# A change to a kernel

A Trainium2 kernel in raw Bass. Each change is traced through the code before it is run; then its result is given, and at the end why.

## The inputs

From the reference program:

~~~python
kernel_name = 'mk_adaln_ffn_d2_seqx_r4_b8ac17'
~~~

The reference program's inputs, by name, type and shape:

~~~text
x: float32 [32, 64, 512]
itok_B_1_198: int32 [32]
itok_B_0_7: int32 [32]
fside_8xS_0: float32 [8, 64]
L0_cond_weights: float32 [200, 64, 64]
L0_ffn_W_r: float32 [8, 512]
L0_ffn_b_r: float32 [8]
L0_ffn_W1: float32 [2048, 512]
L0_ffn_b1: float32 [2048]
L0_ffn_W2: float32 [512, 2048]
L0_ffn_b2: float32 [512]
L0_ffn_A1: float32 [8, 8, 512]
L0_ffn_B1: float32 [8, 2048, 8]
L0_ffn_A2: float32 [8, 8, 2048]
L0_ffn_B2: float32 [8, 512, 8]
L1_cond_weights: float32 [8, 64, 64]
L1_ffn_gate_w: float32 [512, 8]
L1_ffn_w_gate: float32 [8, 512, 352]
L1_ffn_w_up: float32 [8, 512, 352]
L1_ffn_w_down: float32 [8, 352, 512]
L1_ffn_sw_gate: float32 [512, 704]
L1_ffn_sw_up: float32 [512, 704]
L1_ffn_sw_down: float32 [704, 512]
~~~

## The kernel

This version passes the check below. Parts that the changes do not touch are left out, as marked.

~~~python
from contextlib import ExitStack
import concourse.bass as bass
from concourse import mybir
F32 = mybir.dt.float32
F32R = mybir.dt.float32r
BF16 = mybir.dt.bfloat16
I32 = mybir.dt.int32
ALU = mybir.AluOpType
ACT = mybir.ActivationFunctionType
AX = mybir.AxisListType
P = 128
D = 512
DC = D // P
SEQ = 64
E = 8
SUP = 512
TPS = SUP // P
LORA_SCALE = 2.0
def adaln_ffn(nc, x, itok0, itok1, side, cond0, router0, router0_b, w1b, b1, b2, b2s,
              cond1, gate1, wgu1, wdn1, sgu1, sdn1, out):
    N = x.shape[0]
    J = N // P
    NS = N // SUP
    FT = w1b.shape[0]
    ER = router0.shape[1] - E
    assert ER % E == 0
    STEPS = NS * FT
    H1 = wdn1.shape[1]
    HC = -(-H1 // P)
    HP = sdn1.shape[0]
    SH = -(-HP // P)
    FULL = HP // P
    HALF = P // 2
    assert HP - FULL * P == HALF and SH == FULL + 1
    SLOT_TILES = 2 * J + E - 1
    ETAB = SLOT_TILES + 1
    WINDOW = 5
    assert STEPS == 4 * J
    WT = (DC + 1) * P + ER
    WROW = w1b.shape[2]
    UR = ER + 2 * E
    KEEP = FT // 2
    assert WROW == WT + D and SUP == D and NS == 4 and KEEP == 2 * DC
    scr = lambda name, shape, dt=F32: nc.dram_tensor(name, shape, dt, kind="Internal").ap()
# ... lines 45 to 47 left out
    w1s_d = scr("w1s_d", (FT, P, 2 * WT))
# ... lines 49 to 51 left out
    with ExitStack() as top:
        def sem(name):
            return top.enter_context(nc.semaphore(name))
        def tensors(stack):
            return lambda name, shape, dt=F32: stack.enter_context(nc.sbuf_tensor(name, shape, dt))
        psum = lambda name, shape, dt=F32: top.enter_context(nc.psum_tensor(name, shape, dt))
        ps_h = psum("ps_h", [P, 2, SUP])
        ps_y = psum("ps_y", [P, TPS, D])
        ps_u = psum("ps_u", [P, 2, SUP])
        sb = tensors(top)
# ... lines 62 to 73 left out
        sb = tensors(l0)
        w2_hi = sb("w2_hi", [P, FT, D], F32R)
        w2_lo = sb("w2_lo", [P, FT, D], F32R)
        z_base = sb("z_base", [P, 2, SUP], F32R)
        z_step = sb("z_step", [P, 2, SUP], F32R)
# ... lines 79 to 81 left out
        xt_hi, xt_lo = zip(*[[sb(f"xt_{half}{u}", [P, DC, SUP], F32R) for half in ("hi", "lo")]
                             for u in range(2)])
# ... lines 84 to 94 left out
        zf = [sb(f"zf{u}", [P, SUP]) for u in range(2)]
        wb = sb("wb", [P, 2, SUP])
        prep = ExitStack()
        sb = tensors(prep)
# ... lines 99 to 111 left out
        mexp_rest = [sb(f"mexp_rest{k}", [P, J - TPS, P], BF16) for k in range(2)]
        prep.close()
        mainp = ExitStack()
        sb = tensors(mainp)
        h0 = [sb(f"h0{u}", [P, SUP]) for u in range(2)]
        h1 = [sb(f"h1{u}", [P, SUP]) for u in range(2)]
        g_hi = [sb(f"g_hi{u}", [P, SUP], F32R) for u in range(2)]
        g_lo = [sb(f"g_lo{u}", [P, SUP], F32R) for u in range(2)]
        g1_hi = [sb(f"g1_hi{u}", [P, SUP], F32R) for u in range(2)]
        g1_lo = [sb(f"g1_lo{u}", [P, SUP], F32R) for u in range(2)]
        xres = sb("xres", [P, TPS, D])
        zz = sb("zz", [P, SUP])
        zq = sb("zq", [P, SUP])
        z2_hi = sb("z2_hi", [P, SUP], F32R)
        z2_lo = sb("z2_lo", [P, SUP], F32R)
        mainp.close()
        l0.close()
        l1 = ExitStack()
        sb = tensors(l1)
        acc = sb("acc", [P, J, D])
        gate_raw = sb("gate_raw", [P, DC, E])
        gate_hl = sb("gate_hl", [P, DC, 2, E], F32R)
        lg1 = sb("lg1", [P, J, 2, E])
        q1 = {n: sb(f"q1_{n}", [P, J, E]) for n in ("l", "p", "q", "oh0", "oh1")}
        c1 = {n: sb(f"c1_{n}", [P, J]) for n in ("m", "s")}
        w1k = sb("w1k", [P, 2, J])
        pos_i = sb("pos_i", [P, 2, J], I32)
        cnt = [sb(f"cnt{u}", [P, J, E]) for u in range(2)]
        rank = sb("rank", [P, J, E])
        mask16 = sb("mask16", [P, J, E], BF16)
        ex = {n: sb(f"ex_{n}", [P, E]) for n in ("t", "a", "b")}
# ... lines 143 to 155 left out
        sb = tensors(shared)
# ... lines 157 to 174 left out
        sb = tensors(routed)
# ... lines 176 to 209 left out
        z_ok = sem("z_ok")
# ... lines 211 to 216 left out
        xt_lo_done = sem("xt_lo_done")
        xt_st = [sem(f"xt_st{u}") for u in range(2)]
        rch = sem("rch")
        r_max = sem("r_max")
        r_exp = sem("r_exp")
        w01_ok = sem("w01_ok")
        wt_sb = sem("wt_sb")
        wrow_st = sem("wrow_st")
        w2_hi_done = sem("w2_hi_done")
        w2_lo_done = sem("w2_lo_done")
        w1_in = [sem(f"w1_in{u}") for u in range(2)]
        w1_hi_done = sem("w1_hi_done")
        w1_lo_done = sem("w1_lo_done")
        w1_st = [sem(f"w1_st{u}") for u in range(2)]
        w1s_in = [sem(f"w1s_in{u}") for u in range(2)]
        xt_in = [sem(f"xt_in{u}") for u in range(2)]
        wb_in = [sem(f"wb_in{u}") for u in range(2)]
        xres_in = sem("xres_in")
        x1_st = sem("x1_st")
        a_done = sem("a_done")
        z_done = sem("z_done")
        h0_done = sem("h0_done")
        h1_done = sem("h1_done")
        gch = sem("gch")
        g_done = sem("g_done")
        g1_done = sem("g1_done")
        d_done = sem("d_done")
        z2_ok = sem("z2_ok")
        y_done = sem("y_done")
        y_read = sem("y_read")
        ech = sem("ech")
# ... lines 248 to 312 left out
        def opened(eng, *sems, by=1):
            for which in sems:
                eng.sem_inc(which, by)
        def leave(eng, which):
            eng.drain().then_inc(which, 1)
        def through(eng, which, count):
            leave(eng, which)
            eng.wait_ge(which, count)
        block = top.enter_context(nc.Block())
        G_OPS = 4
        XRES_AT, XT_AT = 3, 7
        ROWS_STEPS = 6
        ROUTE_AT = ROWS_STEPS - TPS - 1
        def rows_step_after_gate_up(s, q):
            k = q if s == 0 else q + TPS
            return (s + 1, k) if s + 1 < NS and k < ROWS_STEPS else None
        def rows_step_after_down(s, j):
            return (s + 2, j) if s + 2 < NS else None
        def xt_of(n):
            if n < 2:
                return xt_hi[n], xt_lo[n]
            kept = (w2_hi, w2_lo)[n - 2]
            return kept[:, KEEP:KEEP + DC, :], kept[:, KEEP + DC:FT, :]
        def lgt_at(n, j=0):
            return (n * TPS + j) * 2 * E
        def shared_tile(p):
            return (p - 1) % SH
        def shared_halves(n):
            raw = s_raw[n % 2]
            if n < DC:
                return sg_hi[:, n], sg_lo[:, n], raw[:]
            q = 2 * (n - DC)
            return tuple(t[:, q:q + 2, :].rearrange("p q n -> p (q n)") for t in (sd_hi, sd_lo)) + (raw[:, 0:2 * D],)
        def load_block(eng, n, j, h, landed):
            at = (n * TPS + j) * 2 + h
            b = eng.value_load(it_row[0][0:1, at:at + 1], min_val=0, max_val=cond0.shape[0] // SEQ - 1)
            eng.dma_start(bd[h * SEQ:(h + 1) * SEQ, n * TPS + j, h * SEQ:(h + 1) * SEQ],
                          cond0[bass.ds(b * SEQ, SEQ), :]).then_inc(landed, 16)
        def load_matrix(eng, dst, k, width, which, j, h):
            table = (cond0, cond1)[k]
            off = h * SEQ if width == P else 0
            b = eng.value_load(it_row[k][0:1, bass.ds(j * 2 + h, 1)], min_val=0, max_val=table.shape[0] // SEQ - 1)
            eng.dma_start(dst[h * SEQ:(h + 1) * SEQ, bass.ds(j, 1), off:off + SEQ]
                          .rearrange("p a n -> p (a n)"), table[bass.ds(b * SEQ, SEQ), :]).then_inc(which, 16)
            if k == 1:
                eng.dma_start(side_col[h * SEQ:(h + 1) * SEQ, bass.ds(j, 1)],
                              side[bass.ds(b * SEQ, SEQ), :]).then_inc(which, 16)
        @block.sync
        def _(sp):
# ... lines 362 to 364 left out
            def load_x(n):
                sp.dma_start(x_in[n % 2][:], x[n * SUP:(n + 1) * SUP, :].rearrange("(j p) n -> p j n", p=P))\
                    .then_inc(x_in_s[n % 2], 16)
            def load_bd(n):
                for j in range(TPS):
                    load_block(sp, n, j, 0, bd_in[n][0])
            def load_w1(i):
                sp.wait_ge(w1_lo_done, i + 1)
                if i >= 2:
                    sp.wait_ge(w2_lo_done, i - 1)
                sp.dma_start(w_raw[i % 2][:], w1b[i]).then_inc(w1_in[i % 2], 16)
            def load_weights(s):
                sp.dma_start(wb[:, s % 2, :],
                             wrow_d[s * TPS:(s + 1) * TPS, :].rearrange("(o j) p -> o (j p)", o=1)
                             .partition_broadcast(P)).then_inc(wb_in[s % 2], 16)
            def load_xt(s, n):
                half, src = ((xt_hi, xt_hi_d), (xt_lo, xt_lo_d))[n % 2]
                c = n // 2
                sp.dma_start(half[s % 2][:, c, :].bitcast(F32), src[s - 2][:, c * SUP:(c + 1) * SUP])\
                    .then_inc(xt_in[s % 2], 16)
            def load_xres(s, j):
                sp.dma_start(xres[:, j, :], x[s * SUP + j * P:s * SUP + (j + 1) * P, :]).then_inc(xres_in, 16)
# ... lines 387 to 395 left out
                load_x(n)
                load_bd(n)
            load_w1(1)
            for n in range(2, NS):
                sp.wait_ge(xt_lo_done, 4 + (n + 1) * DC)
                for half, dst in zip(xt_of(n), (xt_hi_d, xt_lo_d)):
                    sp.dma_start(dst[n - 2], half.rearrange("p c n -> p (c n)").bitcast(F32)).then_inc(xt_st[n % 2], 16)
                if n == 2:
                    sp.wait_ge(wt_sb, 1)
                    sp.dma_start(wrow_d[0:TPS, :], rho_t[0][:]).then_inc(wrow_st, 16)
                    sp.wait_ge(wrow_st, 16)
                    load_weights(0)
            def store_w1(f):
                sp.wait_ge(w1_lo_done, f + 3)
                sp.dma_start(w1s_d[f], w_hl[f % 2][:].bitcast(F32)).then_inc(w1_st[f % 2], 16)
            def load_w1s(i):
                u = i % 2
                if i < FT + 2:
                    sp.wait_ge(w1_st[u], 16 * (FT // 2))
                sp.wait_ge(d_done, i)
                sp.wait_ge(h1_done, i + 1)
                sp.dma_start(w_hl[u][:].bitcast(F32), w1s_d[i % FT]).then_inc(w1s_in[u], 16)
            def load_acc(n):
                sp.dma_start(acc[:, n * TPS:(n + 1) * TPS, :],
                             x1_d[n * SUP:(n + 1) * SUP, :].rearrange("(j p) n -> p j n", p=P)).then_inc(acc_in[n], 16)
            def store_x1(s):
                sp.wait_ge(y_read, (s + 1) * TPS)
                sp.dma_start(x1_d[s * SUP:(s + 1) * SUP, :].rearrange("(j p) n -> p j n", p=P), xres[:])\
                    .then_inc(x1_st, 16)
            for s in range(NS):
                for f in range(FT):
                    nxt = s * FT + f + 2
                    if nxt < FT:
                        load_w1(nxt)
                    if s == 0:
                        store_w1(f)
                    if FT <= nxt <= STEPS:
# ... lines 433 to 448 left out
                    if s and s + 1 < NS:
# ... lines 450 to 453 left out
                        if XT_AT <= f < XT_AT + 2 * DC:
                            load_xt(s + 1, f - XT_AT)
            sp.wait_ge(d_done, 2 + STEPS)
            sp.wait_ge(x1_st, 16 + 16 * (NS - 1))
            for n in range(2):
# ... lines 459 to 477 left out
            def load_expert(e):
                if e:
                    sp.wait_ge(e_done, e)
                full = (H1 // P) * P
                gu = DC * 2 * H1
                sp.dma_start(e_raw[:, 0:gu].rearrange("p (c n) -> p c n", c=DC),
                             wgu1[e].rearrange("(c p) n -> p c n", p=P)).then_inc(e_in, 16)
                sp.dma_start(e_raw[:, gu:gu + full // P * D].rearrange("p (c n) -> p c n", n=D),
                             wdn1[e, 0:full, :].rearrange("(c p) n -> p c n", p=P)).then_inc(e_in, 16)
                sp.dma_start(e_raw[0:H1 - full, gu + full // P * D:], wdn1[e, full:H1, :]).then_inc(e_in, 16)
# ... lines 488 to 492 left out
            def store_acc(s):
                sp.wait_ge(sy_read, (s + 1) * TPS)
                sp.dma_start(out[s * SUP:(s + 1) * SUP, :].rearrange("(j p) n -> p j n", p=P),
                             acc[:, s * TPS:(s + 1) * TPS, :]).then_inc(out_st, 16)
# ... lines 497 to 508 left out
        def _(pool):
# ... lines 510 to 512 left out
            nc.gpsimd.iota(rev8[:], pattern=[[-1, E]], base=E, channel_multiplier=0,
                           allow_small_or_imprecise_dtypes=True).then_inc(const_set, 1)
            nc.gpsimd.memset(zero16[:], 0.0).then_inc(const_set, 1)
            nc.gpsimd.memset(ones16[:], 1.0).then_inc(const_set, 1)
            nc.gpsimd.iota(tok_id[:], pattern=[[P, J]], base=0, channel_multiplier=1).then_inc(const_set, 1)
            pool.wait_ge(const_set, 6)
            nc.gpsimd.affine_select(out=tri[:], in_=ones16[:], compare_op=ALU.is_gt, fill=0.0,
                                    base=0, pattern=[[1, P]], channel_multiplier=-1).then_inc(const_set, 1)
            nc.gpsimd.affine_select(out=ident[:], in_=ident[:], compare_op=ALU.not_equal, fill=1.0,
                                    base=0, pattern=[[-1, P]], channel_multiplier=1).then_inc(const_set, 1)
            nc.gpsimd.affine_select(out=ident16[:], in_=ident16[:], compare_op=ALU.not_equal, fill=1.0,
                                    base=0, pattern=[[-1, P]], channel_multiplier=1).then_inc(const_set, 1)
            pool.wait_ge(it_in, 32)
            pool.wait_ge(bd_zero, 1)
# ... lines 527 to 529 left out
            def low_w1(i, u):
                pool.wait_ge(w1_hi_done, i + 1)
                nc.gpsimd.tensor_tensor(w_hl[u][:, WT:WT + ER], w_raw[u][:, WT - ER:WT],
                                        w_hl[u][:, WT - ER:WT].bitcast(F32), ALU.subtract)
                nc.gpsimd.tensor_tensor(w_hl[u][:, WT + ER:2 * WT], w_raw[u][:, 0:WT - ER],
                                        w_hl[u][:, 0:WT - ER].bitcast(F32), ALU.subtract).then_inc(w1_lo_done, 1)
            for f in range(FT):
                low_w1(f, f % 2)
# ... lines 538 to 558 left out
            through(pool, l0_over, 5)
            nc.gpsimd.iota(slot_tab[:, :, 0], pattern=[[1, P]], base=N, channel_multiplier=0).then_inc(slot_set, 1)
            nc.gpsimd.memset(slot_tab[:, :, 1], 0).then_inc(slot_set, 1)
            nc.gpsimd.iota(etile[:], pattern=[[1, ETAB]], base=0, channel_multiplier=0,
                           allow_small_or_imprecise_dtypes=True).then_inc(slot_set, 1)
            for n in range(2, DC + SH // 2):
                if n - 2 < DC and n % 2 == 0:
                    pool.wait_ge(sg_lo_done[0], n // 2)
                elif n - 2 < DC:
                    pool.wait_ge(s_hi_done, n - 1)
                    hi, lo, raw = shared_halves(n - 2)
                    nc.gpsimd.tensor_tensor(lo, raw, hi.bitcast(F32), ALU.subtract).then_inc(sg_lo_done[1], 1)
                    pool.wait_ge(sg_lo_done[1], n // 2)
                else:
                    pool.wait_ge(s_hi_done, n - 1)
                    hi, lo, raw = shared_halves(n - 2)
                    nc.gpsimd.tensor_tensor(lo, raw, hi.bitcast(F32), ALU.subtract).then_inc(sd_lo_done, 1)
                    pool.wait_ge(sd_lo_done, n - 1 - DC)
                load_s(n)
# ... lines 578 to 588 left out
            def gather(t):
                if t >= 4:
                    pool.wait_ge(xgt_done, t - 3)
                pool.indirect_dma_start(out=xg[t % 4][:], out_offset=None, in_=xc_d,
                                        in_offset=bass.IndirectOffsetOnAxis(ap=slot_tok[:, t:t + 1], axis=0))\
                    .then_inc(xg_in[t % 4], 16)
            def scatter_add(t):
                pool.wait_ge(ry_cp, t + 1)
                if t:
                    pool.wait_ge(y_st, 16 * t)
                else:
                    pool.wait_ge(out_st, 16 * NS)
                pool.indirect_dma_start(out=out, in_=yt[t % 4][:], in_offset=None,
                                        out_offset=bass.IndirectOffsetOnAxis(ap=slot_tok[:, t:t + 1], axis=0),
                                        compute_op=ALU.add).then_inc(y_st, 16)
            def x_low(t):
                pool.wait_ge(xg_f_done, t + 1)
                nc.gpsimd.tensor_tensor(xg_lo[:].rearrange("p c n -> p (c n)"), xg_f[:],
                                        xg_hi[:].rearrange("p c n -> p (c n)").bitcast(F32), ALU.subtract)\
                    .then_inc(xg_lo_done, 1)
            def products(t):
                pool.wait_ge(ru_done, t + 1)
                if t:
                    pool.wait_ge(rgt_done, t)
                nc.gpsimd.tensor_tensor(rg[:, 0:H1], rs[:], ru[:], ALU.mult).then_inc(rg_done, 1)
            def g_low(t):
                pool.wait_ge(rgt_f_done, t + 1)
                nc.gpsimd.tensor_tensor(rgt_lo[:].rearrange("p c n -> p (c n)"), rgt_f[:],
                                        rgt_hi[:].rearrange("p c n -> p (c n)").bitcast(F32), ALU.subtract)\
                    .then_inc(rgt_lo_done, 1)
# ... lines 619 to 643 left out
        def _(act):
# ... lines 645 to 655 left out
            def high_w2(f):
                act.wait_ge(w1_in[f % 2], 16 * (f // 2 + 1))
                if f == KEEP:
                    for u in range(2):
                        act.wait_ge(xt_st[u], 32)
                nc.scalar.copy(w2_hi[:, f, :], w_raw[f % 2][:, WT:WROW]).then_inc(w2_hi_done, 1)
            def high_w1(f):
                u = f % 2
                act.wait_ge(w1_in[u], 16 * (f // 2 + 1))
                if f >= 2:
                    act.wait_ge(w1_st[u], 16 * (f // 2))
                    act.wait_ge(d_done, f)
                    act.wait_ge(h1_done, f + 1)
                nc.scalar.copy(w_hl[u][:, 0:WT], w_raw[u][:, 0:WT]).then_inc(w1_hi_done, 1)
            def high_x(n):
                for c in range(DC):
                    act.wait_ge(cond_done, 1 + n * DC + c + 1)
                    nc.scalar.copy(xt_of(n)[0][:, c, :], ps_y[:, c, :]).then_inc(xt_hi_done, 1)
            def logits_and_u1(n):
                act.wait_ge(u1_done, n + 1)
                act.wait_ge(lgt_done, n)
                nc.scalar.copy(lg_t[:], ps_h[ER:UR, n % 2, :]).then_inc(lgt_cp, 1)
                act.wait_ge(u1_read, n + 1)
                nc.scalar.copy(u1t[ER:P, n * SUP:(n + 1) * SUP], u1t[0:ER, n * SUP:(n + 1) * SUP]).then_inc(u1_twice, 1)
            def exps(k, js):
                act.wait_ge(r_max, k + 1)
                nc.scalar.activation(rt["q"][:, js], rt["l"][:, js], ACT.Exp).then_inc(r_exp, 1)
            def masks(n):
                s, k = n // 2, n % 2
                act.wait_ge(mt_done, n + 1)
                nc.scalar.copy((m_base, m_step)[k][:, s * SUP:(s + 1) * SUP], ps_y[:, n % 4, :]).then_inc(mt_read, 1)
            def rho_rows(k):
                act.wait_ge(w01t_done, k + 1)
                nc.scalar.copy(rho_t[k][:], ps_u[0:(TPS, J - TPS)[k], 1, (k + 2) * P:(k + 3) * P]).then_inc(wt_sb, 1)
# ... lines 690 to 707 left out
            def gelus(i, f, u):
                b = bias1[:, f:f + 1]
                act.wait_ge(a_done, i + 1)
                act.wait_ge(g_done, i + 1)
                nc.scalar.activation(h0[u][:], ps_h[:, u, :], ACT.Gelu_apprx_tanh, bias=b).then_inc(h0_done, 1)
                act.wait_ge(z_done, i + 3)
                act.wait_ge(g1_done, i + 1)
                nc.scalar.activation(h1[u][:], ps_h[:, u, :], ACT.Gelu_apprx_tanh, bias=b).then_inc(h1_done, 1)
# ... lines 716 to 728 left out
            def high_s(n):
                u = n % 2
                act.wait_ge(s_in[u], 32 * (n // 2 + 1) + (16 if n == DC + SH // 2 - 1 else 0))
                hi, lo, raw = shared_halves(n)
                nc.scalar.copy(hi, raw).then_inc(s_hi_done, 1)
            def rows_step(s, k):
                if k in (2, 3):
                    for c in (2 * k - 4, 2 * k - 3):
                        act.wait_ge(xt1_done, s * DC + c + 1)
                        if s >= 2:
                            act.wait_ge(gu_done, (s - 1) * SH)
                        nc.scalar.copy(xs_hi[s % 2][:, c, :], ps_u[:, c % 2, :]).then_inc(xs_hi_done, 1)
                if k == 4:
                    act.wait_ge(lg1_done, s + 1)
                    if s:
                        act.wait_ge(lgt1_done, s)
                    nc.scalar.copy(lgt1[:], ps_u[0:2 * E, 0, :]).then_inc(lgt1_cp, 1)
# ... lines 746 to 753 left out
            for s in range(NS):
                for q in range(SH):
# ... lines 756 to 759 left out
                    if shared_tile(q) < FULL:
                        nc.scalar.activation(sh_s[:], ps_h[:, q % 2, :], ACT.Silu).then_inc(sil_done, 1)
                    else:
                        for k in range(2):
                            nc.scalar.activation(sh_s[k * HALF:(k + 1) * HALF, :], ps_h[0:HALF, q % 2, :], ACT.Silu)
                        nc.scalar.copy(sh_u[:], ps_h[HALF:P, q % 2, :]).then_inc(sil_done, 1)
                    if rows_step_after_gate_up(s, q):
                        rows_step(*rows_step_after_gate_up(s, q))
# ... lines 768 to 775 left out
            def x_high(t, first=False):
                act.wait_ge(xgt_done, t + 1)
                nc.scalar.copy(xg_hi[:].rearrange("p c n -> p (c n)"), ps_u[:, 0, :]).then_inc(xg_hi_done, 1)
                if not first:
                    act.wait_ge(xg_lo_done, t)
                nc.scalar.copy(xg_f[:], ps_u[:, 0, :]).then_inc(xg_f_done, 1)
            def silu(t, u, first=False):
                if not first:
                    act.wait_ge(rg_done, t)
                act.wait_ge(rgate_done, t + 1)
                nc.scalar.activation(rs[:], ps_h[:, u, 0:H1], ACT.Silu).then_inc(rs_done, 1)
            def up(t, u):
                act.wait_ge(rup_done, t + 1)
                nc.scalar.copy(ru[:], ps_y[:, u, 0:H1]).then_inc(ru_done, 1)
            def g_high(t, first=False):
                act.wait_ge(rgt_done, t + 1)
                nc.scalar.copy(rgt_hi[:].rearrange("p c n -> p (c n)"), ps_u[:, 1, 0:HC * P]).then_inc(rgt_hi_done, 1)
                if not first:
                    act.wait_ge(rgt_lo_done, t)
                nc.scalar.copy(rgt_f[:], ps_u[:, 1, 0:HC * P]).then_inc(rgt_f_done, 1)
            def weigh(t, n, stored):
                if stored is not None:
                    act.wait_ge(y_st, stored)
                act.wait_ge(ry_done, 1 + t + 1)
                nc.scalar.activation(yt[n][:], ps_y[:, 2 + n % 2, :], ACT.Copy, scale=slot_w[:, bass.ds(t, 1)])\
                    .then_inc(ry_cp, 1)
            def copies(t, n, stored, nxt=True, nxt2=True):
                u = n % 2
                if nxt:
                    silu(t + 1, 1 - u)
                g_high(t, first=stored is None and n == 0)
                if nxt:
                    up(t + 1, 1 - u)
                if nxt2:
                    x_high(t + 2)
                weigh(t, n, stored)
# ... lines 812 to 824 left out
        def _(dve):
# ... lines 826 to 832 left out
            dve.wait_ge(small_in, 16 * 5)
            nc.vector.tensor_copy(ur_hi[:, :, 0:ER + E], ur_raw[:]).then_inc(split_small, 1)
            nc.vector.tensor_copy(b2s_hi[:], b2s_raw[:]).then_inc(split_small, 1)
            dve.wait_ge(split_small, 2)
            nc.vector.tensor_tensor(ur_hi[:, :, ER + E:UR], ur_raw[:, :, ER:ER + E],
                                    ur_hi[:, :, ER:ER + E].bitcast(F32), ALU.subtract).then_inc(split_small, 1)
            nc.vector.tensor_tensor(u1_lo[:], ur_raw[:, :, 0:ER], ur_hi[:, :, 0:ER].bitcast(F32), ALU.subtract)\
                .then_inc(split_small, 1)
            nc.vector.tensor_tensor(b2s_lo[:], b2s_raw[:], b2s_hi[:].bitcast(F32), ALU.subtract).then_inc(split_small, 1)
            def low_x(n):
                hi, lo = xt_of(n)
                for c in range(DC):
                    dve.wait_ge(xt_hi_done, n * DC + c + 1)
                    nc.vector.tensor_tensor(lo[:, c, :], ps_y[:, c, :], hi[:, c, :].bitcast(F32),
                                            ALU.subtract).then_inc(xt_lo_done, 1)
            def u1_rows(n):
                dve.wait_ge(u1_done, n + 1)
                nc.vector.tensor_copy(u1t[0:ER, n * SUP:(n + 1) * SUP], ps_h[0:ER, n % 2, :]).then_inc(u1_read, 1)
            def logits(n):
                dve.wait_ge(lgt_done, n + 1)
                link(nc.vector.tensor_copy(lg[:, n * TPS:(n + 1) * TPS].rearrange("p j k e -> p (j k e)"),
                                           ps_u[:, 0, lgt_at(n):lgt_at(n + 1)]))
                dve.sem_inc(lu_done, 1)
            count = [0]
            def link(ins):
                count[0] += 1
                ins.then_inc(rch, 1)
                dve.wait_ge(rch, count[0])
            def over_e(col):
                return col.unsqueeze(2).to_broadcast([P, col.shape[1], E])
            tt = nc.vector.tensor_tensor
            def softmax(rt, rc, parts, bias, r_max, r_exp, js=slice(0, J), turn=1):
                l, p, q, m, s = (t[:, js] for t in (rt["l"], rt["p"], rt["q"], rc["m"], rc["s"]))
                width = js.stop - js.start
                link(tt(p, parts[:, js, 0, :], parts[:, js, 1, :], ALU.add))
                if bias is not None:
                    link(tt(p, p, bias.unsqueeze(1).to_broadcast([P, width, E]), ALU.add))
                link(nc.vector.tensor_reduce(m, p, AX.X, ALU.max))
                tt(l, p, over_e(m), ALU.subtract).then_inc(r_max, 1)
                dve.wait_ge(r_exp, turn)
                link(nc.vector.tensor_reduce(m, q, AX.X, ALU.add))
                link(nc.vector.reciprocal(s, m))
                link(tt(p, q, over_e(s), ALU.mult))
            def choose(rt, rc, k, w, js=slice(0, J)):
                p, q, m, oh = (t[:, js] for t in (rt["p"], rt["q"], rc["m"], rt[f"oh{k}"]))
                width = js.stop - js.start
                link(nc.vector.tensor_reduce(w, p, AX.X, ALU.max))
                link(tt(q, p, over_e(w), ALU.is_equal))
                link(tt(q, q, rev8[:].unsqueeze(1).to_broadcast([P, width, E]), ALU.mult))
                link(nc.vector.tensor_reduce(m, q, AX.X, ALU.max))
                link(tt(oh, q, over_e(m), ALU.is_equal))
                if k == 0:
                    link(nc.vector.tensor_scalar(q, p, 1.0, None, ALU.add))
                    link(tt(q, q, oh, ALU.mult))
                    link(tt(p, p, q, ALU.subtract))
            def route(k, js):
# ... lines 889 to 892 left out
                tt(rho[:, js], w01[:, 1, js], rho[:, js], ALU.mult).then_inc(w01_ok, 1)
                tt(wsum[:, js], w01[:, 0, js], w01[:, 1, js], ALU.add)
                link(tt(rt["l"][:, js], rt["oh1"][:, js], rt["oh0"][:, js], ALU.subtract))
                for c, oh in ((0, rt["oh0"]), (1, rt["l"])):
                    width = js.stop - js.start
                    nc.vector.tensor_scalar((mexp_first, mexp_rest)[k][c][:].rearrange("p j (a e) -> p j a e", e=E),
                                            oh[:, js].unsqueeze(2).to_broadcast([P, width, P // E, E]),
                                            LORA_SCALE, None, ALU.mult).then_inc(mexp_ok, 1)
            def place_z(n):
                s, k = n // 2, n % 2
                z, cols = (z_base, z_step)[k][:, s % 2, :], slice(s * SUP, (s + 1) * SUP)
                dve.wait_ge(mt_read, n + 1)
                dve.wait_ge(u1_twice, s + 1)
                link(tt(zf[k][:], u1t[:, cols], (m_base, m_step)[k][:, cols], ALU.mult))
                link(nc.vector.tensor_copy(z, zf[k][:]))
                tt(z[ER:P], zf[k][ER:P, :], z[ER:P].bitcast(F32), ALU.subtract).then_inc(z_ok, 1)
            def low_w2(f):
                dve.wait_ge(w2_hi_done, f + 1)
                tt(w2_lo[:, f, :], w_raw[f % 2][:, WT:WROW], w2_hi[:, f, :].bitcast(F32), ALU.subtract)\
                    .then_inc(w2_lo_done, 1)
            low_x(0)
            low_x(1)
            u1_rows(0)
            low_x(2)
            logits(0)
            route(0, slice(0, TPS))
            u1_rows(1)
            logits(1)
            low_x(3)
            u1_rows(2)
            logits(2)
# ... lines 924 to 930 left out
            def hidden_tile(i, v, u):
                n = i * G_OPS
                dve.wait_ge(h1_done, i + 3)
                tt(h1[u][:], h1[u][:], wb[:, v, :], ALU.mult).then_inc(gch, 1)
                dve.wait_ge(h0_done, i + 1)
# ... lines 936 to 940 left out
                dve.wait_ge(gch, n + 3)
                tt(g_lo[u][:], h0[u][:], g_hi[u][:].bitcast(F32), ALU.subtract).then_inc(g_done, 1)
                nc.vector.tensor_copy(g1_hi[u][:], h1[u][:]).then_inc(gch, 1)
                dve.wait_ge(gch, n + 4)
                tt(g1_lo[u][:], h1[u][:], g1_hi[u][:].bitcast(F32), ALU.subtract).then_inc(g1_done, 1)
            def bias_rows(s):
                dve.wait_ge(xres_in, (s + 1) * 16 * TPS)
                for j in range(TPS):
                    jj = s * TPS + j
                    last = nc.vector.scalar_tensor_tensor(out=xres[:, j, :], in0=b2_rows[:], scalar=wsum[:, jj:jj + 1],
                                                          in1=xres[:, j, :], op0=ALU.mult, op1=ALU.add)
                last.then_inc(xb_done, 1)
            def low_rank(s):
                dve.wait_ge(d_done, 2 + (s + 1) * FT)
                cols = slice(s * SUP, (s + 1) * SUP)
                tt(zz[:], ps_u[:, 0, :], m_base[:, cols], ALU.mult).then_inc(ech, 1)
                tt(zq[:], ps_u[:, 1, :], m_step[:, cols], ALU.mult).then_inc(ech, 1)
                dve.wait_ge(ech, s * 4 + 2)
                tt(zz[:], zz[:], zq[:], ALU.add).then_inc(ech, 1)
                dve.wait_ge(ech, s * 4 + 3)
                dve.wait_ge(y_done, 1 + s * TPS)
                nc.vector.tensor_copy(z2_hi[:], zz[:]).then_inc(ech, 1)
                dve.wait_ge(ech, s * 4 + 4)
                tt(z2_lo[:], zz[:], z2_hi[:].bitcast(F32), ALU.subtract).then_inc(z2_ok, 1)
            def add_sums(s):
                dve.wait_ge(xb_done, s + 1)
                for j in range(TPS):
                    jj = s * TPS + j
                    dve.wait_ge(y_done, 1 + jj + 1)
                    nc.vector.scalar_tensor_tensor(out=xres[:, j, :], in0=ps_y[:, j, :], scalar=w01[:, 0, jj:jj + 1],
                                                   in1=xres[:, j, :], op0=ALU.mult, op1=ALU.add).then_inc(y_read, 1)
# ... lines 972 to 997 left out
            def diagonals(s):
                u = s % 2
                for h in range(2):
                    rows = slice(h * SEQ, (h + 1) * SEQ)
                    nc.vector.tensor_copy(bdq[u][rows, :, h * SEQ:(h + 1) * SEQ],
                                          cw1[rows, s * TPS:(s + 1) * TPS, :]).then_inc(bdq_done, 1)
            for h in range(2):
                dve.wait_ge(cw1_in[h], 16 * 2 * J)
# ... lines 1006 to 1008 left out
            def low_s(n):
                dve.wait_ge(s_hi_done, n + 1)
                hi, lo, raw = shared_halves(n)
                tt(lo, raw, hi.bitcast(F32), ALU.subtract).then_inc(sg_lo_done[0], 1)
            def rows_step(s, k):
                if k < 2:
# ... lines 1015 to 1024 left out
                elif k < 4:
                    for c in (2 * k - 4, 2 * k - 3):
                        dve.wait_ge(xs_hi_done, s * DC + c + 1)
                        tt(xs_lo[s % 2][:, c, :], ps_u[:, c % 2, :], xs_hi[s % 2][:, c, :].bitcast(F32),
                           ALU.subtract).then_inc(xs_lo_done, 1)
                elif k == 5:
                    dve.wait_ge(lgt1_done, s + 1)
                    nc.vector.tensor_copy(lg1[:, s * TPS:(s + 1) * TPS].rearrange("p j k e -> p (j k e)"),
                                          ps_u[:, 1, 0:TPS * 2 * E]).then_inc(lg1_read, 1)
            def route_tokens(k):
                if k == 0:
                    dve.wait_ge(lg1_read, NS)
                    softmax(q1, c1, lg1[:], None, r1_max, r1_exp)
                choose(q1, c1, k, w1k[:, k, :])
                if k == 1:
                    tt(mask16[:], q1["oh0"][:], q1["oh1"][:], ALU.add).then_inc(mask_ok, 1)
# ... lines 1041 to 1120 left out
            dve.wait_ge(gate_done, 1)
            tt(gate_hl[:, :, 1, :], gate_raw[:], gate_hl[:, :, 0, :].bitcast(F32), ALU.subtract).then_inc(gate_done, 1)
            rows_step(0, 2)
            rows_step(0, 3)
# ... lines 1125 to 1128 left out
            for s in range(NS):
                for q in range(SH):
# ... lines 1131 to 1136 left out
                    else:
                        tt(sh_g[0:HALF, :], sh_s[0:HALF, :], sh_u[:], ALU.mult)
                        tt(sh_g[HALF:P, :], sh_s[HALF:P, :], ps_h[HALF:P, q % 2, :], ALU.mult).then_inc(mul_done, 1)
                    dve.wait_ge(mul_done, i + 1)
                    if s:
# ... lines 1142 to 1144 left out
                    if o < FULL:
                        tt(sh_lo[:, o, :], sh_g[:], sh_hi[:, o, :].bitcast(F32), ALU.subtract).then_inc(slo_done, 1)
                    else:
                        tt(sh_hi[HALF:P, o, :], sh_g[HALF:P, :], sh_hi[HALF:P, o, :].bitcast(F32), ALU.subtract)\
# ... lines 1149 to 1186 left out
        def _(pe):
            mm = nc.tensor.matmul
            def logit_rows(n):
                pe.wait_ge(lgt_cp, n + 1)
                pe.wait_ge(lu_done, n)
                for j in range(TPS):
                    at = lgt_at(n, j)
                    last = nc.tensor.transpose(ps_u[:, 0, at:at + 2 * E], lg_t[:, j * P:(j + 1) * P],
                                               ident[0:2 * E, 0:2 * E])
                last.then_inc(lgt_done, 1)
            def keep_warm(bank, count):
                for _ in range(count):
                    mm(bank, zero16[:, 0:P], zero16[:], start=True, stop=True)
# ... lines 1200 to 1203 left out
            keep_warm(ps_h[:, 0, :], 30)
            def cond_x(n, between=None):
                u = n % 2
                pe.wait_ge(bd_in[n][0], 16 * TPS)
                if n == 0:
                    pe.wait_ge(bd_in_act, 16 * (TPS // 2))
                pe.wait_ge(bd_in[n][1], 16 * (TPS if n else TPS // 2))
                pe.wait_ge(x_in_s[u], (n // 2 + 1) * 16)
                for c in range(DC):
# ... lines 1213 to 1233 left out
            def rho_rows(k):
                pe.wait_ge(w01_ok, k + 1)
                pe.wait_ge(wt_sb, k)
                first, many = ((0, TPS), (TPS, J - TPS))[k]
                nc.tensor.transpose(ps_u[0:many, 1, (k + 2) * P:(k + 3) * P], rho[:, first:first + many], ident[:])\
                    .then_inc(w01t_done, 1)
            def masks(s):
                pe.wait_ge(mexp_ok, 2 if s == 0 else 4)
                for n in (2 * s, 2 * s + 1):
                    if n >= 4:
                        pe.wait_ge(mt_read, n - 3)
                    spread = mexp_rest[n % 2][:, (s - 1) * TPS:s * TPS] if s else mexp_first[n % 2][:]
                    for j in range(TPS):
                        last = mm(ps_y[:, n % 4, j * P:(j + 1) * P], spread[:, j], ident16[:], start=True, stop=True)
                    last.then_inc(mt_done, 1)
            def w_chunk(u, half, c):
                at = half * (WT + ER) + c * P
                return w_hl[u][:, at:at + P]
            def hidden_x(i, v, u, n):
                if n is None:
                    pe.wait_ge(w1_lo_done, i + 3)
                else:
                    pe.wait_ge(w1s_in[u], n * 16)
                pe.wait_ge(h1_done, i + 1)
                for c in range(DC):
                    mm(ps_h[:, u, :], w_chunk(u, 0, c), xt_hi[v][:, c, :], start=(c == 0), stop=False)
                    mm(ps_h[:, u, :], w_chunk(u, 0, c), xt_lo[v][:, c, :], start=False, stop=False)
                    mm(ps_h[:, u, :], w_chunk(u, 1, c), xt_hi[v][:, c, :], start=False, stop=False)
            def hidden_z(s, u):
                pe.wait_ge(z_ok, 2 * s + 1)
                zb = z_base[:, s % 2, :]
                mm(ps_h[:, u, :], w_chunk(u, 0, DC), zb, start=False, stop=False)
                mm(ps_h[:, u, :], w_chunk(u, 1, DC), zb, start=False, stop=True).then_inc(a_done, 1)
            def hidden(i, s, v, u, n):
                hidden_x(i, v, u, n)
                hidden_z(s, u)
            def second(i, s, u):
                pe.wait_ge(h0_done, i + 1)
                chunk = lambda half, c: w_chunk(u, half, c)
                pe.wait_ge(z_ok, 2 * (s + 1))
                zs = z_step[:, s % 2, :]
                mm(ps_h[:, u, :], chunk(0, DC), zs, start=False, stop=False, skip_group_check=True)
                mm(ps_h[:, u, :], chunk(1, DC), zs, start=False, stop=True, skip_group_check=True)\
                    .then_inc(z_done, 1)
            def down(i, f, u, half, s=0):
                first = isinstance(f, int) and f == 0
                if half == 0:
                    pe.wait_ge(g_done, i + 3)
                    if s == 0:
                        pe.wait_ge(w2_lo_done, i + 1)
                kw = dict(stop=False, skip_group_check=True)
                sl = lambda t: t[:, bass.ds(f, 1), :].rearrange("p a n -> p (a n)")
                for j in range(half * 2, half * 2 + 2):
                    cols = slice(j * P, (j + 1) * P)
                    if first and s:
                        pe.wait_ge(y_read, (s - 1) * TPS + j + 1)
                    mm(ps_y[:, j, :], g_hi[u][:, cols], sl(w2_hi), start=first, **kw)
                    mm(ps_y[:, j, :], g_hi[u][:, cols], sl(w2_lo), start=False, **kw)
                    mm(ps_y[:, j, :], g_lo[u][:, cols], sl(w2_hi), start=False, **kw)
                a2 = w_hl[1 - u][:, WT - ER:WT + ER]
                if half == 1:
                    pe.wait_ge(g1_done, i + 3)
                hi, lo = ((g_hi, g_lo), (g1_hi, g1_lo))[half]
                mm(ps_u[:, half, :], a2, hi[u][:], start=first, **kw)
                last = mm(ps_u[:, half, :], a2, lo[u][:], start=False, **kw)
                if half == 1:
                    last.then_inc(d_done, 1)
            def step(i, s, v, f, u, n):
                hidden(i, s, v, u, n)
                down(i - 1, f - 1, 1 - u, 0, s)
                second(i, s, u)
                down(i - 1, f - 1, 1 - u, 1, s)
            def sums_end(s):
                pe.wait_ge(z2_ok, s + 1)
                for j in range(TPS):
                    cols = slice(j * P, (j + 1) * P)
                    mm(ps_y[:, j, :], z2_hi[:, cols], b2s_hi[:], start=False, stop=False, skip_group_check=True)
                    mm(ps_y[:, j, :], z2_hi[:, cols], b2s_lo[:], start=False, stop=False, skip_group_check=True)
                    mm(ps_y[:, j, :], z2_lo[:, cols], b2s_hi[:], start=False, stop=True, skip_group_check=True)\
                        .then_inc(y_done, 1)
            def super_tile(s, v):
                base = s * FT
                rows = (s - 1) * (FT // 2) + 1
                if s:
                    hidden_x(base + 1, v, 1, rows)
                hidden_z(s, 1)
                second(base, s, 0)
                if s:
                    sums_end(s - 1)
                second(base + 1, s, 1)
                if s == 0:
                    rho_rows(1)
                    for k in range(1, NS):
                        masks(k)
                    pe.wait_ge(wt_sb, 2)
                    pe.wait_ge(mt_read, 2 * NS)
                down(base, 0, 0, 0, s)
                down(base, 0, 0, 1, s)
                with pe.Fori(1, FT // 2) as m:
                    for u in range(2):
                        step(m * 2 + (base + u), s, v, m * 2 + u, u, m + rows if s else None)
                if s + 1 < NS:
                    if s + 1 >= 2:
                        pe.wait_ge(xt_in[1 - v], 16 * 2 * DC)
                    hidden(base + FT, s + 1, 1 - v, 0, rows + FT // 2)
                else:
                    pe.wait_ge(w1s_in[0], 16 * (rows + FT // 2))
                    pe.wait_ge(h1_done, base + FT + 2)
                    keep_warm(ps_h[:, 0, :], 8)
                down(base + FT - 1, FT - 1, 1, 0, s)
                down(base + FT - 1, FT - 1, 1, 1, s)
            cond_x(0)
            cond_x(1)
            router_and_u1(0)
            cond_x(2, between=0)
            router_and_u1(1)
            cond_x(3, between=1)
            router_and_u1(2)
            rho_rows(0)
            pe.wait_ge(xt_lo_done, 4 + NS * DC)
            masks(0)
            router_and_u1(3)
# ... lines 1356 to 1438 left out
            for s in range(NS):
                for q in range(SH):
# ... lines 1441 to 1443 left out
                    if (s, q) == (NS - 2, ROUTE_AT + 2):
                        pe.wait_ge(mask_ok, 1)
                        mask_row = mask16[:].rearrange("p j e -> p (j e)")
                        mm(ps_u[:, 0, 0:P], tri[:], mask_row, start=True, stop=True)
                        mm(ps_u[:, 0, P:2 * P], ones16[:], mask_row, start=True, stop=True).then_inc(cnt_done, 1)
                for j in range(TPS):
                    down_shared(s, j)
# ... lines 1451 to 1459 left out
            def experts(t):
                packed = pe.value_load(etab[0:1, bass.ds(t, 1)], min_val=0, max_val=E ** WINDOW - 1)
                return [(packed // E ** n % E, packed // E ** n % 2) for n in range(WINDOW)]
            def turn_x(t, u, n, first=False):
                pe.wait_ge(xg_in[u], n)
                if not first:
                    pe.wait_ge(xg_f_done, t)
                for c in range(DC):
                    last = nc.tensor.transpose(ps_u[:, 0, c * P:(c + 1) * P], xg[u][:, c * P:(c + 1) * P], ident[:])
                last.then_inc(xgt_done, 1)
# ... lines 1470 to 1486 left out
            def turn_g(t):
                pe.wait_ge(rg_done, t + 1)
                if not isinstance(t, int) or t:
                    pe.wait_ge(rgt_f_done, t)
                for c in range(HC):
                    last = nc.tensor.transpose(ps_u[:, 1, c * P:(c + 1) * P], rg[:, c * P:(c + 1) * P], ident[:])
                last.then_inc(rgt_done, 1)
# ... lines 1494 to 1509 left out
            def slot_tile(t, u, x_buf, n, this, after, nxt=True, nxt2=True):
                if nxt:
                    gate_or_up(t + 1, 1 - u, after, 0)
                turn_g(t)
                if nxt:
                    gate_or_up(t + 1, 1 - u, after, 1)
                if nxt2:
                    turn_x(t + 2, x_buf, n)
                down_routed(t, u, this)
# ... lines 1519 to 1538 left out
_OUT = (32, 64, 512)
# ... lines 1540 to 1571 left out
def kernel(**inputs):
    import concourse.bacc as _bacc
    from concourse.bass_utils import run_bass_kernel_spmd as _run
    nc = _bacc.Bacc("TRN2", target_bir_lowering=False, num_devices=1)
    arrays, args = {}, []
    for name, a in layouts(inputs).items():
        arrays[f"in_{name}"] = a
        args.append(nc.dram_tensor(f"in_{name}", a.shape, mybir.dt.from_np(a.dtype), kind="ExternalInput").ap())
    out = nc.dram_tensor("out_x", (2048 + P, 512), F32, kind="ExternalOutput").ap()
    adaln_ffn(nc, *args, out)
    r = _run(nc, [arrays], core_ids=[0])
    return r.results[0]["out_x"][:2048].reshape(_OUT)
~~~

## The check

Each version is built for the chip and then run in the instruction-level simulator with its race detector on. The run must end, and the outputs must be finite and agree with the reference within bounds. A version can fail by a data race, a semaphore race, a deadlock, NaN or inf, wrong values, a read of memory that it has not written, or a refusal by the build. The simulator fills memory that was never written with NaN and refuses most reads of bytes that still belong to an earlier tile.

## Change 1, to the kernel above

~~~diff
--- before.py
+++ after.py
@@ -124,6 +124,7 @@
         zq = sb("zq", [P, SUP])
         z2_hi = sb("z2_hi", [P, SUP], F32R)
         z2_lo = sb("z2_lo", [P, SUP], F32R)
+        b1_low = [sb(f"b1_low{u}", [P, P], F32R) for u in range(2)]
         mainp.close()
         l0.close()
         l1 = ExitStack()
@@ -229,6 +230,7 @@
         w1_lo_done = sem("w1_lo_done")
         w1_st = [sem(f"w1_st{u}") for u in range(2)]
         w1s_in = [sem(f"w1s_in{u}") for u in range(2)]
+        b1_low_in = sem("b1_low_in")
         xt_in = [sem(f"xt_in{u}") for u in range(2)]
         wb_in = [sem(f"wb_in{u}") for u in range(2)]
         xres_in = sem("xres_in")
@@ -408,12 +410,19 @@
             def store_w1(f):
                 sp.wait_ge(w1_lo_done, f + 3)
                 sp.dma_start(w1s_d[f], w_hl[f % 2][:].bitcast(F32)).then_inc(w1_st[f % 2], 16)
+            def load_b1_low(i, landed):
+                at = WT + ER + DC * P
+                sp.dma_start(b1_low[i % 2][ER:P, :].bitcast(F32), w1s_d[i % FT, ER:P, at:at + P]).then_inc(landed, 16)
             def load_w1s(i):
                 u = i % 2
                 if i < FT + 2:
                     sp.wait_ge(w1_st[u], 16 * (FT // 2))
+                if i == FT:
+                    load_b1_low(FT, b1_low_in)
                 sp.wait_ge(d_done, i)
                 sp.wait_ge(h1_done, i + 1)
+                if i < STEPS:
+                    load_b1_low(i + 1, w1s_in[u])
                 sp.dma_start(w_hl[u][:].bitcast(F32), w1s_d[i % FT]).then_inc(w1s_in[u], 16)
             def load_acc(n):
                 sp.dma_start(acc[:, n * TPS:(n + 1) * TPS, :],
@@ -905,7 +914,8 @@
                 dve.wait_ge(u1_twice, s + 1)
                 link(tt(zf[k][:], u1t[:, cols], (m_base, m_step)[k][:, cols], ALU.mult))
                 link(nc.vector.tensor_copy(z, zf[k][:]))
-                tt(z[ER:P], zf[k][ER:P, :], z[ER:P].bitcast(F32), ALU.subtract).then_inc(z_ok, 1)
+                low = (slice(0, ER), slice(ER, P))[k]
+                tt(z[low], zf[k][low, :], z[low].bitcast(F32), ALU.subtract).then_inc(z_ok, 1)
             def low_w2(f):
                 dve.wait_ge(w2_hi_done, f + 1)
                 tt(w2_lo[:, f, :], w_raw[f % 2][:, WT:WROW], w2_hi[:, f, :].bitcast(F32), ALU.subtract)\
@@ -1249,32 +1259,42 @@
             def w_chunk(u, half, c):
                 at = half * (WT + ER) + c * P
                 return w_hl[u][:, at:at + P]
-            def hidden_x(i, v, u, n):
+            def hidden_x(i, v, u, n, begun=False):
                 if n is None:
                     pe.wait_ge(w1_lo_done, i + 3)
                 else:
-                    pe.wait_ge(w1s_in[u], n * 16)
+                    pe.wait_ge(w1s_in[u], n * 32)
                 pe.wait_ge(h1_done, i + 1)
+                kw = dict(stop=False, skip_group_check=True)
                 for c in range(DC):
-                    mm(ps_h[:, u, :], w_chunk(u, 0, c), xt_hi[v][:, c, :], start=(c == 0), stop=False)
-                    mm(ps_h[:, u, :], w_chunk(u, 0, c), xt_lo[v][:, c, :], start=False, stop=False)
-                    mm(ps_h[:, u, :], w_chunk(u, 1, c), xt_hi[v][:, c, :], start=False, stop=False)
-            def hidden_z(s, u):
+                    mm(ps_h[:, u, :], w_chunk(u, 0, c), xt_hi[v][:, c, :], start=(c == 0 and not begun), **kw)
+                    mm(ps_h[:, u, :], w_chunk(u, 0, c), xt_lo[v][:, c, :], start=False, **kw)
+                    mm(ps_h[:, u, :], w_chunk(u, 1, c), xt_hi[v][:, c, :], start=False, **kw)
+            def hidden_z(s, u, paired=False):
                 pe.wait_ge(z_ok, 2 * s + 1)
                 zb = z_base[:, s % 2, :]
-                mm(ps_h[:, u, :], w_chunk(u, 0, DC), zb, start=False, stop=False)
-                mm(ps_h[:, u, :], w_chunk(u, 1, DC), zb, start=False, stop=True).then_inc(a_done, 1)
-            def hidden(i, s, v, u, n):
-                hidden_x(i, v, u, n)
-                hidden_z(s, u)
-            def second(i, s, u):
+                kw = dict(start=False, skip_group_check=True)
+                if not paired:
+                    mm(ps_h[:, u, :], w_chunk(u, 1, DC), zb, stop=False, **kw)
+                mm(ps_h[:, u, :], w_chunk(u, 0, DC), zb, stop=True, **kw).then_inc(a_done, 1)
+            def second(i, s, u, nxt=None, begin=True):
                 pe.wait_ge(h0_done, i + 1)
-                chunk = lambda half, c: w_chunk(u, half, c)
                 pe.wait_ge(z_ok, 2 * (s + 1))
                 zs = z_step[:, s % 2, :]
-                mm(ps_h[:, u, :], chunk(0, DC), zs, start=False, stop=False, skip_group_check=True)
-                mm(ps_h[:, u, :], chunk(1, DC), zs, start=False, stop=True, skip_group_check=True)\
-                    .then_inc(z_done, 1)
+                kw = dict(start=False, skip_group_check=True)
+                mm(ps_h[:, u, :], w_chunk(u, 0, DC), zs, stop=False, **kw)
+                if nxt is None:
+                    mm(ps_h[:, u, :], w_chunk(u, 1, DC), zs, stop=True, **kw).then_inc(z_done, 1)
+                    return
+                pe.wait_ge(z_ok, 2 * nxt + 1)
+                if begin:
+                    pe.wait_ge(h1_done, i + 2)
+                low_z(u, s, 1 - u, nxt, begin)
+            def low_z(u, s, w, nxt, begin):
+                mm(ps_h[:, u, :], w_chunk(u, 1, DC)[0:ER], z_step[0:ER, s % 2, :], start=False, stop=True,
+                   skip_group_check=True)
+                mm(ps_h[:, w, :], b1_low[w][ER:P, :], z_base[ER:P, nxt % 2, :], start=begin, stop=False,
+                   skip_group_check=True).then_inc(z_done, 1)
             def down(i, f, u, half, s=0):
                 first = isinstance(f, int) and f == 0
                 if half == 0:
@@ -1298,10 +1318,11 @@
                 last = mm(ps_u[:, half, :], a2, lo[u][:], start=False, **kw)
                 if half == 1:
                     last.then_inc(d_done, 1)
-            def step(i, s, v, f, u, n):
-                hidden(i, s, v, u, n)
+            def step(i, s, v, f, u, n, nxt):
+                hidden_x(i, v, u, n, begun=s > 0)
+                hidden_z(s, u, paired=s > 0)
                 down(i - 1, f - 1, 1 - u, 0, s)
-                second(i, s, u)
+                second(i, s, u, nxt)
                 down(i - 1, f - 1, 1 - u, 1, s)
             def sums_end(s):
                 pe.wait_ge(z2_ok, s + 1)
@@ -1316,11 +1337,14 @@
                 rows = (s - 1) * (FT // 2) + 1
                 if s:
                     hidden_x(base + 1, v, 1, rows)
-                hidden_z(s, 1)
-                second(base, s, 0)
-                if s:
+                    second(base, s, 0, s, begin=False)
+                    hidden_z(s, 1, paired=True)
                     sums_end(s - 1)
-                second(base + 1, s, 1)
+                    second(base + 1, s, 1, s)
+                else:
+                    hidden_z(s, 1)
+                    second(base, s, 0)
+                    second(base + 1, s, 1)
                 if s == 0:
                     rho_rows(1)
                     for k in range(1, NS):
@@ -1329,15 +1353,22 @@
                     pe.wait_ge(mt_read, 2 * NS)
                 down(base, 0, 0, 0, s)
                 down(base, 0, 0, 1, s)
-                with pe.Fori(1, FT // 2) as m:
+                with pe.Fori(1, FT // 2 - 1) as m:
                     for u in range(2):
-                        step(m * 2 + (base + u), s, v, m * 2 + u, u, m + rows if s else None)
+                        step(m * 2 + (base + u), s, v, m * 2 + u, u, m + rows if s else None, s if s else None)
+                for u in range(2):
+                    f = FT - 2 + u
+                    if s == 0 and u:
+                        pe.wait_ge(b1_low_in, 16)
+                    nxt = s + u if s + u < NS and s + u else None
+                    step(base + f, s, v, f, u, rows + FT // 2 - 1 if s else None, nxt)
                 if s + 1 < NS:
                     if s + 1 >= 2:
                         pe.wait_ge(xt_in[1 - v], 16 * 2 * DC)
-                    hidden(base + FT, s + 1, 1 - v, 0, rows + FT // 2)
+                    hidden_x(base + FT, 1 - v, 0, rows + FT // 2, begun=True)
+                    hidden_z(s + 1, 0, paired=True)
                 else:
-                    pe.wait_ge(w1s_in[0], 16 * (rows + FT // 2))
+                    pe.wait_ge(w1s_in[0], 32 * (rows + FT // 2) - 16)
                     pe.wait_ge(h1_done, base + FT + 2)
                     keep_warm(ps_h[:, 0, :], 8)
                 down(base + FT - 1, FT - 1, 1, 0, s)
~~~

### Trace

1. The diff, hunk by hunk.
 - `b1_low`: two [128,128] F32R SBUF tensors in `mainp`, 512 B per partition each.
 - `b1_low_in`: one new semaphore.
 - `load_b1_low` and `load_w1s` (sync queue): an extra DMA into `b1_low[i % 2][ER:P]`, counted on `b1_low_in` for i = FT, else on `w1s_in[u]`.
 - `place_z` (vector): the low rows are now 0:ER for k = 0 (`z_base`) and ER:P for k = 1.
 - `hidden_x`, `hidden_z`, `second`, new `low_z` (tensor): PSUM `ps_h` banks 0 and 1, half-K matmuls, and the wait `n * 32`.
 - `step`, `super_tile`: new call order, a loop shortened by one, two peeled steps, and a final wait of `32 * (...) - 16`.

2. Constants. KEEP = FT//2 = 2·DC = 8, so FT = 16; NS = 4, STEPS = 64 = 4·J with J = 16. The slice `u1t[ER:P]` is copied from `u1t[0:ER]`, so ER = 64. WT = 5·128 + 64 = 704. The high half of `w_hl` is [0:704] and the low half [704:1408]; `w_chunk(u,1,4)` starts at 768 + 512 = 1280 and ends at 1408 = 2·WT. `load_b1_low` uses at = 704 + 64 + 512 = 1280, the same columns. Shapes agree: [64,128] on both sides.

3. What the B chunk and z hold. Previously z rows 0:64 were high and 64:128 low, with `w_chunk(u,0,DC)` giving B_hi on both row halves, so B_hi·z_hi + B_hi·z_lo. `w_chunk(u,1,DC)` times all of z adds B_lo·z_hi and, if its lower rows are nonzero, B_lo·z_lo. The B rows must therefore be duplicated for rows 64:128.

 After the change z_base has low rows at 0:64 and high rows at 64:128; z_step remains high above and low below. `low_z` uses `w_chunk(u,1,DC)[0:ER]` with `z_step[0:ER]`, which is B_lo·z_hi, and `b1_low[w][ER:P]` with `z_base[ER:P]`, also B_lo·z_hi. Dropping B_lo·z_lo is negligible. The two K = 64 matmuls occupy row groups 0-63 and 64-127.

 Is low over `z[0:ER]` from `zf[0:ER]` right? It needs `zf` rows 0:64 to equal z at full precision; `u1t` rows repeat, and `m_base` rows repeat if the mask does, as `over P // E` does. The link before the subtract orders the read. The value holds.

4. The row-tile hazard: could the two `low_z` matmuls run concurrently into one bank? They target banks u and w = 1-u, different banks, which the Trainium skill's PSUM page permits for different row tiles. Neighbours: before the first comes full-K `w_chunk(u,0,DC)` in bank u, which uses all rows. After the second, in bank w, comes either `hidden_x` or `hidden_z`, all full-K. Full-K into the same bank overlaps both row groups, so these full-K neighbours follow in queue order; the half-K matmuls of different calls that share a bank (`w_chunk(u,1,DC)[0:ER]` and `b1_low[w][ER:P]`) are ordered by PE's `h1_done` and `h0_done` waits. That holds.

5. Increment coverage. z_done is on the second `low_z` matmul only. The TensorE page says matmuls complete in program order, so the bank-u matmul is finished when z_done rises. ScalarE then reads bank u. Meanwhile PE writes bank w = 1-u with `start=True`; is bank w free? It holds step i-1's hidden value, whose second gelu raises h1_done. `h1_done` is waited at i+1 in `hidden_x(i)` for bank u; the initial offset is shown by `gelus`, where h1 of step i makes h1_done i+3, as `hidden_tile` waits i+3. So h1_done ≥ i+2 means h1 of step i-1 is read. Bank w belongs to step i-1 and `second` waits `h1_done, i + 2`. That closes.

6. Deadlock of that wait: h1 of step i-1 needs z_done ≥ i+2, raised by second(i-1), which is earlier. It also needs `g1_done` from the vector engine for i-3. No cycle there.

7. begin=False: at s ≥ 1, `second(base,s,0,s,begin=False)` follows `hidden_x(base+1, v, 1, rows)`, whose `start=(c == 0)` opened bank 1 (begun False). Then low_z adds B_lo·z into bank 1 with start False, and `hidden_z(s,1,paired=True)` adds the high part. Then `second(base+1,s,1,s)` begins bank 0 for base+2. Its wait is `h1_done ≥ base+3`, h1 of base, needing z_done from second(base). Good. Step base+2 uses `begun=True`, u = 0. Good.

8. Does each begun step have a starter, and the reverse? For s = 0 the loop is Fori(1, 7): f = 2..13, nxt None, `begun=s>0` False, full matmuls. Peeled f = 14: nxt = s+u = 0, so `s + u < NS and s + u` gives None; f = 15: nxt = 1, which begins bank 0 for base+16, and `hidden_x(..., begun=True)`. Good. For s = 1: f = 14 gets nxt 1, starting bank 1 for f = 15; f = 15 gets nxt 2. For s = 3: f = 14 nxt 3; f = 15: 4 < 4 false, None; full second with `w_chunk(u,1,DC)`. The final branch does no hidden. Good.

9. The z waits: f = 15 of tile s waits `z_ok ≥ 2(s+1)+1`, place_z(2(s+1)). For s = 0 that is place_z(2), which needs `mt_read ≥ 3`; masks precede. But does vector place it before something needing later PE work? `z_base[:, s % 2]` slot 1 for s = 1 has no predecessor; for s = 2 slot 0 still belongs to s = 0, long done. The place_z calls are in unprinted lines (924-997). Before, `hidden(base+FT, s+1)` waited the same count, before the `down` of base+15. Now `second(base+15)` waits, before `down(base+14, half 1)`. If place_z were issued after hidden_tile(base+15) or bias_rows(s), does hidden_tile need second(base+15)? `hidden_tile(i)` first waits `h1_done, i + 3`, which needs z_done of i. So if place_z(2(s+1)) followed hidden_tile(base+15), a cycle would form. Its place is not printed; previously hidden(base+16) stood before down(base+15), allowing it either way.

10. Slot of `b1_low`. `load_b1_low(i+1, w1s_in[u])` in load_w1s(i), u = i%2, loads buffer (i+1)%2 with row block i+1. The waits are d_done ≥ i and h1_done ≥ i+1. d_done starts at 2, as `dve.wait_ge(d_done, 2 + (s+1)*FT)` says, so d_done ≥ i means down(i-3) complete, and h1_done ≥ i+1 means h1 of step i-2, hence second(i-2) complete. Buffer (i+1)%2 last held step i-1, read by low_z in second(i-2), with w = step i-1's bank. z_done came with that matmul and h1 of i-2 followed. Free. Good.
 First load: load_b1_low(16) into buffer 0, unused before; its source w1s_d[0] is ordered by `w1_st[0] ≥ 128`, all even stores. load_b1_low(17) in load_w1s(16) reads w1s_d[1], stored on w1_st[1]. load_w1s(16) waits only `w1_st[0] ≥ 128`. Is w1s_d[1] ordered?

11. w1_st[1] has increments from f = 1,3..15. The sync queue does not itself wait w1_st[1] before load_w1s(16). ScalarE's high_w1(3) waits `w1_st[1] ≥ 16`, which shows store 1 landed; then it copies, pool raises w1_lo_done for 3, and sync's `store_w1(3)` waits `w1_lo_done, 6`. So store 1 landed before sync passes store 3, long before load_w1s(16). Ordered transitively.

12. Arrival for the consumer: begun step i+1 (low_z in second(i)) needs load_b1_low(i+1), counted on w1s_in[i%2] in load_w1s(i). `hidden_x(i)` waits `w1s_in[u] ≥ n*32`: both DMAs of each of n loads. For i = 64: no b1_low, so 32·25-16 = 784: rows = 17, +8 = 25. Loads on buffer 0: i = 16..64 even = 25. Correct. The first, for second(15), is covered by b1_low_in ≥ 16.
 Two DMAs share w1s_in[u], but full total is waited, and the next load on u follows PE's use via h1_done. No partial fill.

13. Does sync deadlock? load_w1s(16) needs h1_done ≥ 17, h1 of 14, and d_done ≥ 16, down(13). second(15) waits b1_low_in, issued before those waits. Its w1_st[0] ≥ 128 needs store 14, ready at w1_lo_done. However, load_w1s(16) is called at f = 14 (nxt = 16) after store_w1(14); store 15 follows at f = 15. Fine.

14. SBUF: 1 KiB more in `mainp`; the total cannot be formed. `b1_low` may alias prep tensors (stack reuse after `prep.close()`), or l1 buffers opened later at the same addresses. Does the sync queue's first write to `b1_low` come after prep ends? By store 14, prep's x_in and cond matter are consumed: w1_hi_done for f ≥ 2 needs h1_done progress, i.e. PE steps 0..12, after routers. But `mexp_rest` is the last prep tensor and is read by masks(3), before down(base): steps beyond, d_done ≥ 14. Ordered. At the end, l1 reuse waits `d_done, 2 + STEPS`.

15. Operand checks: matmul partitions 64:128 start at 64 for both operands, output [128,512] in one bank; F32R both. `z[0:ER]` subtract has all inputs at partition 0. Legal. A start at 64 with K = 64 is a 64-row tile.

16. Weighing. Data flow, counts and starts all close. The riskiest access is `b1_low[w]` in low_z, closed by `pe.wait_ge(w1s_in[u], n * 32)` and the h1_done wait. The residual doubt is the unprinted position of place_z against the earlier wait of step 9. The forecast is a pass.

Verdict before the run: it passes the check (chance of passing: 75 in 100).

### Result

The version passed the check.

## Why change 1 passed

A near version deadlocked:

~~~text
DeadlockException: Deadlock detected!
simulate(): machine quiescent with 9 timeline(s) still parked — deadlock:
  The program has branches, so an instruction said to be still to come may never run.
  Core 0: PE is stuck at I-5856 (EventSemaphore, just before kernel.py:1270): w1s_in1 (Sem148) is 752 and must be >= 768. Everything found on this core that adds to it has run; SP I-655 (DMACopy, kernel.py:426) is the last in program order.
  Core 0: ACT is stuck at I-2318 (EventSemaphore, just before kernel.py:721): a_done (Sem156) is 63 and must be >= 64. PE I-5870 (Matmult, kernel.py:1279) would add 1, but comes 13 instructions after I-5856, where PE is stuck.
[cut]
~~~

From that version to this one:

~~~diff
--- before.py
+++ after.py
@@ -422,5 +422,5 @@
                 sp.wait_ge(d_done, i)
                 sp.wait_ge(h1_done, i + 1)
-                if i + 1 < STEPS:
+                if i < STEPS:
                     load_b1_low(i + 1, w1s_in[u])
                 sp.dma_start(w_hl[u][:].bitcast(F32), w1s_d[i % FT]).then_inc(w1s_in[u], 16)
~~~

The likeliest break was the count on `w1s_in[u]`, now fed by two DMAs per load. The rule comes from the code. `hidden_x` waits `n * 32`, so every load whose step PE waits for that way must add 32. Only the load behind the final `32 * (rows + FT // 2) - 16` may add 16.

With STEPS = 64, odd loads run from 17 to 63, which is 24 loads. Step 63 has n = 17 + 8 - 1 = 24, so it waits for 768. `if i < STEPS` lets load 63 issue `load_b1_low(64)`, giving 24 × 32 = 768. No step reads that copy; it serves the count. Load 64 skips it, so the even semaphore ends at 24 × 32 + 16 = 784, exactly the last wait.

The near version's `if i + 1 < STEPS` drops the copy at load 63, leaving 23 × 32 + 16 = 752. The message says `w1s_in1` is 752 and must be >= 768, with everything that adds to it already run. ACT then lacks `a_done` 64, because the matmul that adds it comes after PE's stuck wait.

The data is safe too: `load_w1s` waits `h1_done, i + 1` before overwriting a `b1_low` slot, after the earlier reader's step.

On a chip. No chip run of this version is shown, and a pass in the simulator leaves that open.

The trace in hindsight. The forecast was right. Step 12 decided it: both DMAs of each load are counted, and 32·25 - 16 = 784 matches the 25 even loads. It recounted only the even semaphore at the end; the odd one, 24 × 32 = 768 at step 63, is the count that the near version breaks. Step 9 left open where `place_z` sits among unprinted lines; the run ended, so that cycle is not there. Step 3 assumed that the weight rows and mask rows repeat, which rests partly on the unprinted `layouts`; the matching outputs support it. Step 14 could not form the space total; the build accepted it.

To carry over. When a second DMA is added to a semaphore whose waits are a multiple of the load number, recount the last load of each parity under its `if`: a copy that nobody reads may still be needed for the count.
